# A change to a kernel

A Trainium2 kernel in raw Bass. Each change is traced through the code before it is run; then its result is given, and at the end why.

## The inputs

From the reference program:

~~~python
kernel_name = 'mk_xattn_seq_d2_seqx_r2_97a2a7'
~~~

The reference program's inputs, by name, type and shape:

~~~text
x: float32 [8, 512, 640]
ctx_2048: float32 [8, 77, 1024]
fside_S_0: float32 [512]
L0_xattn_Wq: float32 [640, 640]
L0_xattn_Wk: float32 [640, 1024]
L0_xattn_Wv: float32 [640, 1024]
L0_xattn_Wk_ip: float32 [640, 1024]
L0_xattn_Wv_ip: float32 [640, 1024]
L0_xattn_Wo: float32 [640, 640]
L0_xattn_bo: float32 [640]
L1_xattn_W_q: float32 [640, 640]
L1_xattn_W_k: float32 [1024, 640]
L1_xattn_W_v: float32 [1024, 640]
L1_xattn_W_k_ip: float32 [1024, 640]
L1_xattn_W_v_ip: float32 [1024, 640]
L1_xattn_W_out: float32 [640, 640]
L1_xattn_b_out: float32 [640]
~~~

## The kernel

This version passes the check below. Parts that the changes do not touch are left out, as marked.

~~~python
from contextlib import ExitStack
import concourse.bass as bass
from concourse import mybir
F32 = mybir.dt.float32
F32R = mybir.dt.float32r
I32 = mybir.dt.int32
ALU = mybir.AluOpType
ACT = mybir.ActivationFunctionType
AX = mybir.AxisListType
B, S, C, E_CTX, L = 8, 512, 640, 1024, 77
H = 20
D = C // H
P = 128
N_IP = 4
L_TEXT = L - N_IP
KC = C // P
KE = E_CTX // P
NT = S // P
HG = P // D
G = H // HG
GL = HG * L
SCALE = float(D) ** -0.5
SEM_SCALE = 0.5
EPS = 1e-12
WIN = 96
WIN_IP = WIN + HG * N_IP
E_PAD = WIN - L + 1
E_ROW = NT * GL + E_PAD
TOK = B * L
SLOTS = 10
RSQRT_MAGIC = 0x5F3759DF - (1 << 22)
NEWTON_STEPS = 3
PASSES = ((0, 0), (0, 1), (1, 0))
def program(nc, xT, ctxT, mask, L0_WqT, L0_WkT, L0_WvT, L0_WoT, L0_bo, L1_Wq, L1_Wk, L1_Wv, L1_Wkip, L1_Wvip,
            L1_Wo, L1_bo, outT):
    x1T = nc.dram_tensor("x1T", (B, C, S), F32, kind="Internal").ap()
    keys = [nc.dram_tensor(f"keys{i}", (B, P, 2, G, L), F32, kind="Internal").ap() for i in range(2)]
    values = [nc.dram_tensor(f"values{i}", (TOK, C), F32, kind="Internal").ap() for i in range(2)]
    values_ip = nc.dram_tensor("values_ip", (B * N_IP, C), F32, kind="Internal").ap()
    gram = nc.dram_tensor("gram", (B, L, L), F32, kind="Internal").ap()
    split_weights = [nc.dram_tensor(f"split_weights{i}", (P, 2, KC, C), F32, kind="Internal").ap() for i in range(2)]
    with ExitStack() as ctx:
        sb = lambda name, shape, dt: ctx.enter_context(nc.sbuf_tensor(name, shape, dt))
        wq_hl = sb("wq_hl", [P, 2, KC, C], F32R)
        wo_hl = sb("wo_hl", [P, 2, KC, C], F32R)
        with ExitStack() as early:
            craw = early.enter_context(nc.sbuf_tensor("craw", [P, KE, TOK], F32))
# ... lines 48 to 53 left out
def context_block(nc, ctxT, weights, later_weights, x0, keys, values, values_ip, gram, split_weights, wq_hl, wo_hl, x_hl, craw):
    K0, V0, KIP, VIP, K1, V1 = range(6)
    TB = -(-TOK // P)
    NB_H = B // 2
    HALF = NB_H * L
    NIP = B * N_IP
    KM = (G + 1) // 2
    VC = C // 2
    BANKS = 6
    K_RING = 3
    k_chunks = lambda j: [(j, 0, KM * P), (j, KM * P, C - KM * P)]
    v_chunks = lambda j: [(j, 0, VC), (j, VC, VC)]
    (k0a, k0b), (k1a, k1b) = k_chunks(K0), k_chunks(K1)
    (v0a, v0b), (v1a, v1b), (kipa, kipb), (vipa, vipb) = (v_chunks(j) for j in (V0, V1, KIP, VIP))
    chunks = [k0a, k0b, v0a, kipa, v0b, kipb, vipa, k1a, vipb, k1b, v1a, v1b]
    WQ1, WO1, X0, WQ0, WO0 = "wq1", "wo1", "x0", "wq0", "wo0"
    beside = {k1a: [WQ1], k1b: [WO1], v1a: [X0, WQ0], v1b: [WO0]}
    loads = [chunks[0]]
    for i, chunk in enumerate(chunks):
        loads += chunks[i + 1:i + 2] + beside.get(chunk, [])
    k_parts = lambda load: ((0, KE // 2), (KE // 2, KE)) if load in chunks else ((0, KC // 2 + 1), (KC // 2 + 1, KC))
    ctx_parts = [(0, 0, KE // 2), (0, KE // 2, KE), (1, 0, KE)]
    with ExitStack() as ctx:
        sb = lambda name, shape, dt=F32: ctx.enter_context(nc.sbuf_tensor(name, shape, dt))
        ps = lambda name, shape: ctx.enter_context(nc.psum_tensor(name, shape, F32))
        sem = lambda name: ctx.enter_context(nc.semaphore(name))
# ... lines 80 to 111 left out
        w1_out = [sem(f"w1_out{i}") for i in range(2)]
        def units_of(chunk):
            j, c0, n = chunk
            if j in (K0, K1):
                return [(j, m, h) for h in range(2) for m in range(c0 // P, (c0 + n) // P)]
            return [(j, t, c0) for t in range(1 if j in (KIP, VIP) else TB)]
        units = [u for chunk in chunks for u in units_of(chunk)]
        index = {u: i for i, u in enumerate(units)}
# ... lines 120 to 126 left out
        def read_out(u):
            if u in kindex:
                return k_lo, kindex[u] + 1
            if u[0] == KIP:
                return kip_cp[kip_engine(u)], 1
            return v_cp[vindex[u] % 2], vindex[u] // 2 + 1
        def raw_view(load, q):
            if load in chunks:
                return raw[q % 2][:, 0:KE * load[2]].rearrange("p (k c) -> p k c", k=KE)
            n = S if load == X0 else C
            return raw[q % 2][:, 0:KC * n].rearrange("p (k c) -> p k c", k=KC)
        def split_target(load):
            if load in chunks:
                return whl[chunks.index(load) % 2][:, :, :, 0:load[2]]
            return {WQ1: wq_hl, WO1: wo_hl, X0: x_hl, WQ0: wq_hl, WO0: wo_hl}[load][:]
# ... lines 142 to 144 left out
            def load(q, what, ks=None):
                if what in chunks:
                    j, c0, n = what
                    src = weights[j][:, c0:c0 + n]
                else:
                    src = x0 if what == X0 else later_weights[what]
                dst, src = raw_view(what, q), src.rearrange("(k p) c -> p k c", p=P)
                return pool.dma_start(dst, src) if ks is None else pool.dma_start(dst[:, ks[0]:ks[1]], src[:, ks[0]:ks[1]])
            def load_ctx(i):
                h, k0, k1 = ctx_parts[i]
                pool.dma_start(craw[:, k0:k1, h * HALF:(h + 1) * HALF],
                               ctxT.rearrange("(k p) t -> p k t", p=P)[:, k0:k1, h * HALF:(h + 1) * HALF]).then_inc(ctx_in[i], 16)
# ... lines 157 to 175 left out
        def _(sp):
            def store_k(u):
                i = kindex[u]
                j, m, h = u
                sp.wait_ge(k_lo, i + 1)
                sp.wait_ge(k_hi, i + 1)
                for hl in range(2):
                    sp.dma_start(keys[0 if j == K0 else 1][h * NB_H:(h + 1) * NB_H, :, hl, m, :].rearrange("b p l -> p b l"),
                                 kst[i % K_RING][:, hl, :].bitcast(F32).rearrange("p (b l) -> p b l", l=L)).then_inc(k_out[i % K_RING], 16)
            def store_v(u):
                e, i = vindex[u] % 2, vindex[u] // 2
                j, t, c0 = u
                n = rows_of(j, t)
                sp.wait_ge(v_cp[e], i + 1)
                dst = values_ip if j == VIP else values[0 if j == V0 else 1][t * P:t * P + n, :]
                sp.dma_start(dst[:, c0:c0 + VC], vst[e][i % 2][0:n, :]).then_inc(v_out[e][i % 2], 16)
            for chunk in chunks:
# ... lines 193 to 201 left out
                for i, what in enumerate((WQ1, WO1)):
                    if what in beside.get(chunk, []):
                        sp.wait_ge(w_hi, 2 * loads.index(what) + 2)
                        sp.wait_ge(w_lo, 2 * loads.index(what) + 2)
                        sp.dma_start(split_weights[i], (wq_hl, wo_hl)[i][:].bitcast(F32)).then_inc(w1_out[i], 16)
            for r in range(K_RING):
# ... lines 208 to 215 left out
        def _(act):
            def split_ctx(i):
                h, k0, k1 = ctx_parts[i]
                at = slice(h * HALF, (h + 1) * HALF)
                act.wait_ge(ctx_in[i], 16)
                nc.scalar.activation(chl[:, 0, k0:k1, at], craw[:, k0:k1, at], ACT.Copy).then_inc(c_hi, 1)
            def split(q, part):
                what = loads[q]
                if q == 0:
                    act.wait_ge(first_in[part], 16)
                elif part == 0:
                    act.wait_ge(raw_in[q % 2], 16 * (q // 2 + q % 2))
                if part == 0 and what in chunks and chunks.index(what) >= 2:
                    act.wait_ge(u_ps, jobs_end[chunks[chunks.index(what) - 2]])
                if part == 0 and what == X0:
                    act.wait_ge(g_ps, B)
                    act.wait_ge(c_lo, len(ctx_parts))
                    act.wait_ge(sq_done, 3)
                if part == 0 and what in (WQ0, WO0):
                    act.wait_ge(w1_out[(WQ0, WO0).index(what)], 16)
                k0, k1 = k_parts(what)[part]
                nc.scalar.activation(split_target(what)[:, 0, k0:k1], raw_view(what, q)[:, k0:k1], ACT.Copy).then_inc(w_hi, 1)
            def evac(u):
                act.wait_ge(u_ps, index[u] + 1)
                bank = ups[index[u] % BANKS]
                j = u[0]
                if u in kindex:
                    i = kindex[u]
                    if i >= K_RING:
                        act.wait_ge(k_out[i % K_RING], 32 * (i // K_RING))
                    n = L if j == K0 else L_TEXT
                    nc.scalar.activation(kst[i % K_RING][:, 0, :].rearrange("p (b l) -> p b l", l=L)[:, :, 0:n],
                                         bank[:, 0:HALF].rearrange("p (b l) -> p b l", l=L)[:, :, 0:n],
                                         ACT.Copy).then_inc(k_hi, 1)
                elif j == KIP:
                    nc.scalar.activation(kip[:, u[2]:u[2] + VC], bank[0:NIP, 0:VC], ACT.Copy).then_inc(kip_cp[0], 1)
                else:
                    i, n = vindex[u] // 2, rows_of(j, u[1])
                    if i >= 2:
                        act.wait_ge(v_out[0][i % 2], 16 * (i // 2))
                    nc.scalar.activation(vst[0][i % 2][0:n, :], bank[0:n, 0:VC], ACT.Copy).then_inc(v_cp[0], 1)
            for i in range(2):
                split(0, i)
                split_ctx(i)
            split_ctx(2)
            for i, chunk in enumerate(chunks):
                for what in chunks[i + 1:i + 2] + beside.get(chunk, []):
                    for part in range(2):
                        split(loads.index(what), part)
                for u in units_of(chunk):
                    if u in kindex or u[0] == KIP and kip_engine(u) == 0 or u in vindex and vindex[u] % 2 == 0:
                        evac(u)
                if chunk == v0b:
                    for b in range(B):
                        act.wait_ge(g_ps, b + 1)
                        nc.scalar.activation(gst[:, b, 0:L_TEXT], mps[b % 2][0:L, 0:L_TEXT], ACT.Copy).then_inc(g_cp, 1)
                if chunk == kipb:
                    act.wait_ge(kipT_ps, 1)
                    nc.scalar.activation(kipT[:, 0], mps[1][:, 0:G * NIP].rearrange("p (g t) -> p g t", t=NIP),
                                         ACT.Copy).then_inc(kipT_hi, 1)
        @block.vector
        def _(dve):
            def split_ctx(i):
                h, k0, k1 = ctx_parts[i]
                at = slice(h * HALF, (h + 1) * HALF)
                dve.wait_ge(c_hi, i + 1)
                nc.vector.tensor_tensor(chl[:, 1, k0:k1, at], craw[:, k0:k1, at], chl[:, 0, k0:k1, at].bitcast(F32),
                                        ALU.subtract).then_inc(c_lo, 1)
            def split(q, part):
                what = loads[q]
                dve.wait_ge(w_hi, 2 * q + part + 1)
                k0, k1 = k_parts(what)[part]
                w = split_target(what)
                nc.vector.tensor_tensor(w[:, 1, k0:k1], raw_view(what, q)[:, k0:k1], w[:, 0, k0:k1].bitcast(F32),
                                        ALU.subtract).then_inc(w_lo, 1)
            def evac(u):
                bank = ups[index[u] % BANKS]
                j = u[0]
                if u in kindex:
                    i = kindex[u]
                    _, m, h = u
                    n = L if j == K0 else L_TEXT
                    dve.wait_ge(k_hi, i + 1)
                    view = lambda a: a.rearrange("p (b l) -> p b l", l=L)
                    kv = [view(kst[i % K_RING][:, hl, :]) for hl in range(2)]
                    if j == K1:
                        dve.wait_ge(kipT_lo, 1)
                        for hl in range(2):
                            nc.vector.tensor_copy(
                                kv[hl][:, :, L_TEXT:L],
                                kipT[:, hl, m, h * NB_H * N_IP:(h + 1) * NB_H * N_IP].bitcast(F32).rearrange("p (b n) -> p b n", n=N_IP))
                    nc.vector.tensor_tensor(kv[1][:, :, 0:n], view(bank[:, 0:HALF])[:, :, 0:n],
                                            kv[0][:, :, 0:n].bitcast(F32), ALU.subtract).then_inc(k_lo, 1)
                    return
                dve.wait_ge(u_ps, index[u] + 1)
                if j == KIP:
                    nc.vector.tensor_copy(kip[:, u[2]:u[2] + VC], bank[0:NIP, 0:VC]).then_inc(kip_cp[1], 1)
                else:
                    i, n = vindex[u] // 2, rows_of(j, u[1])
                    if i >= 2:
                        dve.wait_ge(v_out[1][i % 2], 16 * (i // 2))
                    nc.vector.tensor_copy(vst[1][i % 2][0:n, :], bank[0:n, 0:VC]).then_inc(v_cp[1], 1)
            for i in range(2):
                split(0, i)
                split_ctx(i)
            split_ctx(2)
            for i, chunk in enumerate(chunks):
                for what in chunks[i + 1:i + 2] + beside.get(chunk, []):
                    for part in range(2):
                        split(loads.index(what), part)
                if chunk == k0b:
                    dve.wait_ge(c_lo, len(ctx_parts))
                    for hl in range(2):
                        src = chl[:, hl].bitcast(F32).rearrange("p k (b l) -> p k b l", l=L)[:, :, :, L_TEXT:L]
                        nc.vector.tensor_copy(cip[:, hl].rearrange("p k (b n) -> p k b n", n=N_IP), src).then_inc(sq_done, 1)
                    src = craw[:].rearrange("p k (b l) -> p k b l", l=L)[:, :, :, L_TEXT:L]
                    nc.vector.tensor_tensor(cipsq[:].rearrange("p k (b n) -> p k b n", n=N_IP), src, src,
                                            ALU.mult).then_inc(sq_done, 1)
                for u in units_of(chunk):
                    if u in kindex or u[0] == KIP and kip_engine(u) == 1 or u in vindex and vindex[u] % 2 == 1:
                        evac(u)
                if chunk == k0b:
                    dve.wait_ge(norm_ps, 1)
                    nc.vector.tensor_scalar(ripn[:], mps[0][:, 0:NIP], EPS * EPS, None, ALU.max).then_inc(norm_mx, 1)
                if chunk == v0b:
                    dve.wait_ge(norm_r, 1)
                    for b in range(B):
                        dve.wait_ge(g_cp, b + 1)
                        nc.vector.scalar_tensor_tensor(
                            out=gst[:, b, L_TEXT:L], in0=mps[b % 2][0:L, L_TEXT:L], scalar=SEM_SCALE,
                            in1=ripn[0:L, b * N_IP:(b + 1) * N_IP], op0=ALU.mult, op1=ALU.mult).then_inc(g_sc, 1)
                if chunk == kipb:
                    dve.wait_ge(kipT_hi, 1)
# ... lines 349 to 404 left out
def attention_block(nc, xs, split_weights, bias, keys, values, mask, values_ip, gram, wq_hl, wo_hl, x_hl):
    PV_LAG = (6, 7)
    NEWTON = 4 * NEWTON_STEPS
    keys_of = lambda layer: (L, L_TEXT)[layer]
    row_parts = lambda n: [slice(0, n)] if n == L else [slice(0, n - 1), slice(n - 1, n)]
    PARTS = len(row_parts(L_TEXT))
    with ExitStack() as ctx:
        sb = lambda name, shape, dt=F32: ctx.enter_context(nc.sbuf_tensor(f"a_{name}", shape, dt))
        ps = lambda name, shape: ctx.enter_context(nc.psum_tensor(f"a_{name}", shape, F32))
        sem = lambda name: ctx.enter_context(nc.semaphore(f"a_{name}"))
# ... lines 415 to 439 left out
        pT = [sb(f"pT{i}", [P, HG, S]) for i in range(2)]
# ... lines 441 to 443 left out
        o_ps = ps("o_ps", [P, S])
# ... lines 445 to 457 left out
        den_done, rden_done, prob_done = sem("den_done"), sem("rden_done"), sem("prob_done")
        t_ready, t_copied = sem("t_ready"), sem("t_copied")
        pv_ready, o_hi, o_lo = sem("pv_ready"), sem("o_hi"), sem("o_lo")
        y_out = sem("y_out")
        att_done = sem("att_done")
        valip_in, gm_in = sem("valip_in"), sem("gm_in")
        g_ready, prod_done, dot_done, norm_done = sem("g_ready"), sem("prod_done"), sem("dot_done"), sem("norm_done")
        seed_step, newton, dotn_done = sem("seed_step"), sem("newton"), sem("dotn_done")
        ip_step, ip_exp, pip_done = sem("ip_step"), sem("ip_exp"), sem("pip_done")
        it_ready, it_copied = sem("it_ready"), sem("it_copied")
        e_v = [e[:, g, 0:NT * GL].rearrange("p (t h l) -> p t h l", t=NT, h=HG) for g in range(G)]
        xs = [x.rearrange("b (k p) s -> b k p s", p=P) for x in xs]
        def schedule(engine, half):
            half(0, 0, 0, None, 0)
            with engine.Fori(0, (B - 2) // 2) as pair:
                half(2 * pair + 1, 1, 0, 0, 0)
                half(2 * pair + 2, 0, 0, 0, 0)
            half(B - 1, 1, 0, 0, 1)
            half(B, 0, 1, 0, 1)
            with engine.Fori(0, (B - 2) // 2) as pair:
                half(2 * pair + B + 1, 1, 1, 1, 1)
                half(2 * pair + B + 2, 0, 1, 1, 1)
            half(2 * B - 1, 1, 1, 1, None)
            half(2 * B, 0, None, 1, None)
        def of(n, parity, cur, prev, slot, lag, count, stride=1, layers=(0, 1)):
            for back in range(2):
                i, rest = divmod(slot + SLOTS * back - lag, stride)
                layer = prev if back else cur
                if rest == 0 and 0 <= i < count and layer in layers:
                    return n - back, parity ^ back, i, layer
            return None
        def s_unit(*a):
            return of(*a, lag=1, count=2 * G)
        def t_unit(*a):
            return of(*a, lag=4, count=2 * G)
        def pv_unit(*a):
            return of(*a, lag=PV_LAG[0], count=G, stride=2, layers=(0,)) or ip_pv_unit(*a)
        def ip_pv_unit(*a):
            return of(*a, lag=PV_LAG[1], count=G, stride=2, layers=(1,))
        def norm_unit(*a):
            return of(*a, lag=6, count=G, stride=2, layers=(1,))
        def first(m, i=0):
            return isinstance(m, int) and m == 0 and i == 0
        def ring_count(m, par, k):
            return 8 * KC * (m - par) + 16 * ((par * KC + k) // 2 + 1)
        def x_count(m, par, k):
            return ring_count(m, par, k) - 16 * ((KC + 1 - (par * KC + k) % 2) // 2)
        def load_x(sp, m, k, layer, par):
            i = (m - 1) * KC + k
            ring = (par * KC + k) % 2
            if layer == 1:
                sp.wait_ge(out_done[ring], ring_count(m - B, par, k) if isinstance(m, int) else 8 * B * G)
            if not (isinstance(m, int) and i < 2):
                sp.wait_ge(x_hi, i - 1)
                sp.wait_ge(x_lo, i - 1)
            sp.dma_start(xraw[ring][:], xs[layer][m - B * layer, k]).then_inc(x_in[ring], 16)
        def load_res(sp, m, par, c, layer):
            ring = (par * G + c) % 2
            if c >= 2:
                sp.wait_ge(y_out, m * G + c - 1)
            sp.dma_start(res[ring][:], xs[layer][m - B * layer, c]).then_inc(res_in[ring], 16)
        def store_out(sp, m, par, c, layer):
            sp.wait_ge(y_out, m * G + c + 1)
            ring = (par * G + c) % 2
            sp.dma_start(xs[layer + 1][m - B * layer, c], outs[ring][:]).then_inc(out_done[ring], 16)
        def load_w1(sp, i, c):
            sp.wait_ge((qp_ready, op_ready)[i], G * (B - 1) + c + 1)
            cols = slice(c * P, (c + 1) * P)
            sp.dma_start((wq_hl, wo_hl)[i][:, :, :, cols].bitcast(F32), split_weights[i][:, :, :, cols]).then_inc(w1_in[c], 16)
        def load_keys(sp, m, g, layer):
            for j in range(HG):
                rows = slice(j * D, (j + 1) * D)
                sp.dma_start(key_bd[rows, :, g, j * L:(j + 1) * L].bitcast(F32),
                             keys[layer][m - B * layer, rows, :, g, :]).then_inc(key_in[g], 16)
        def load_gram(sp, r):
            for rows in row_parts(L_TEXT):
                sp.dma_start(gm[rows, 0:L], gram[r, rows]).then_inc(gm_in, 16)
        def load_values(sp, m, layer):
            b = m - B * layer
            if isinstance(m, int) and m == B:
                sp.dma_start(val[L_TEXT:L, :], val[WIN - N_IP:WIN, :]).then_inc(val_in, 16)
            for rows in row_parts(keys_of(layer)):
                sp.dma_start(val[rows, :], values[layer].rearrange("(b l) c -> b l c", l=L)[b, rows]).then_inc(val_in, 16)
            if layer == 1:
                vip = values_ip.rearrange("(b n) (g j d) -> b n g j d", n=N_IP, j=HG, d=D)
                for j in range(HG):
                    rows = slice(WIN + j * N_IP, WIN + (j + 1) * N_IP)
                    sp.dma_start(val[rows, :].rearrange("p (g j d) -> p g j d", j=HG, d=D)[:, :, j, :],
                                 vip[b, :, :, j, :]).then_inc(valip_in, 16)
        def values_count(m, layer):
            return 16 * (m + 1) if layer == 0 else 16 * (B + 1) + 16 * PARTS * (m - B + 1)
        def pair_view(u):
            m, par, i, layer = u
            g, tp = divmod(i, 2)
            return e_v[g][:, 2 * tp:2 * tp + 2, :, 0:keys_of(layer)]
        def split_x_lo(pool, n, k, par):
            i = (n - 1) * KC + k
            pool.wait_ge(x_hi, i + 1)
            nc.gpsimd.tensor_tensor(x_hl[:, 1, k, :], xraw[(par * KC + k) % 2][:], x_hl[:, 0, k, :].bitcast(F32),
                                    ALU.subtract).then_inc(x_lo, 1)
        def normalise(pool, m, par, i, layer):
            pool.wait_ge(rden_done, 10 * m + i + 1)
            r = den[:, 1, :].rearrange("p (t h) -> p t h", h=HG)
            v = pair_view((m, par, i, layer))
            nc.gpsimd.tensor_tensor(v, v, r.unsqueeze(3).to_broadcast([P, 2, HG, keys_of(layer)]), ALU.mult).then_inc(prob_done, 1)
        def refine_norm(pool, m, par, g, layer):
            two = (par * G + g) % 2
            i = G * (m - B) + g
            base = NEWTON * i
            pool.wait_ge(seed_step, 3 * i + 3)
            for step in range(NEWTON_STEPS):
                c = base + 4 * step
                if step:
                    pool.wait_ge(newton, c)
                nc.gpsimd.tensor_tensor(yx[two][:], y[two][:], y[two][:], ALU.mult).then_inc(newton, 1)
                pool.wait_ge(newton, c + 1)
                nc.gpsimd.tensor_tensor(yx[two][:], yx[two][:], norm2[two][:], ALU.mult).then_inc(newton, 1)
                pool.wait_ge(newton, c + 2)
                nc.gpsimd.tensor_tensor(yx[two][:], three_halves[:], yx[two][:], ALU.subtract).then_inc(newton, 1)
                pool.wait_ge(newton, c + 3)
                nc.gpsimd.tensor_tensor(y[two][:], y[two][:], yx[two][:], ALU.mult).then_inc(newton, 1)
            pool.wait_ge(newton, base + NEWTON)
            pool.wait_ge(dot_done, HG * i + HG)
            for h in range(HG):
                last = nc.gpsimd.tensor_tensor(dot[two][:, h], dot[two][:, h], y[two][:, h].unsqueeze(2).to_broadcast([P, NT, N_IP]),
                                               ALU.mult)
            last.then_inc(dotn_done, 1)
        block = ctx.enter_context(nc.Block())
        @block.sync
        def _(sp):
# ... lines 588 to 595 left out
            sp.dma_start(mask_c[:], mask).then_inc(small_in, 16)
            def half(n, par, cur, prev, nxt):
                has_cur, has_prev, more = cur is not None, prev is not None, nxt is not None
                for slot in range(SLOTS):
# ... lines 600 to 634 left out
        def _(pool):
            for zeros in (val, gm):
                nc.gpsimd.memset(zeros[:], 0.0).then_inc(zeroed, 1)
            nc.gpsimd.memset(three_halves[:], 1.5).then_inc(consts, 1)
            nc.gpsimd.memset(pip[:, :, 0:WIN], 0.0).then_inc(consts, 1)
            nc.gpsimd.memset(ident[:], 0.0).then_inc(ident_0, 1)
            pool.wait_ge(ident_0, 1)
            nc.gpsimd.affine_select(out=ident[:], in_=ident[:], compare_op=ALU.not_equal, fill=1.0, base=0,
                                    pattern=[[-1, P]], channel_multiplier=1).then_inc(consts, 1)
            nc.gpsimd.memset(e[:, :, NT * GL:E_ROW], 0.0).then_inc(consts, 1)
            def half(n, par, cur, prev, nxt):
                for slot in range(SLOTS):
                    a = (n, par, cur, prev, slot)
                    if u := norm_unit(*a):
                        refine_norm(pool, *u)
                    if u := s_unit(*a):
                        normalise(pool, *u)
                    if (u := of(*a, lag=6, count=G, stride=2, layers=(0,))) and isinstance(u[0], int) and u[0] == B - 1:
                        pool.wait_ge(t_ready, 10 * u[0] + 2 * u[2] + 2)
                        nc.gpsimd.memset(e_v[u[2]][:, :, :, L_TEXT:L], 1.0).then_inc(ones_set, 1)
                    if slot >= 5 and nxt is not None:
                        split_x_lo(pool, n + 1, slot - 5, 1 - par)
            schedule(pool, half)
        @block.scalar
        def _(act):
            def split_x_hi(n, k, par):
                ring = (par * KC + k) % 2
                act.wait_ge(x_in[ring], x_count(n, par, k))
                if k == 0:
                    act.wait_ge(qp_ready, G * n)
                nc.scalar.activation(x_hl[:, 0, k, :], xraw[ring][:], ACT.Copy).then_inc(x_hi, 1)
            def half(n, par, cur, prev, nxt):
                has_cur, has_prev, more = cur is not None, prev is not None, nxt is not None
                for slot in range(SLOTS):
                    a = (n, par, cur, prev, slot)
                    if u := of(*a, lag=5, count=2 * G, layers=(1,)):
                        copy_dot(*u, 1)
                    ipu = ip_pv_unit(*a)
                    if not ipu and (u := pv_unit(*a)):
                        evac_o(*u)
                    u = t_unit(*a)
                    if u:
                        m, mp, i, _ = u
                        g, hp = divmod(i, 2)
                        act.wait_ge(t_ready, 10 * m + i + 1)
                        buf = pT[(mp * G + g) % 2]
                        nc.scalar.activation(buf[0:WIN, 2 * hp:2 * hp + 2, :], t_ps[0:WIN], ACT.Copy).then_inc(t_copied, 1)
                    if ipu:
                        act.wait_ge(it_ready, G * (ipu[0] - B) + ipu[2] + 1)
                        nc.scalar.activation(pT[(ipu[1] * G + ipu[2]) % 2][WIN:WIN_IP, :, :],
                                             o_ps[WIN:WIN_IP, :].unsqueeze(1).to_broadcast([HG * N_IP, HG, S]),
                                             ACT.Copy).then_inc(it_copied, 1)
                    if v := s_unit(*a):
                        m, mp, i, layer = v
                        act.wait_ge(sub_done, 10 * m + i + 1)
                        if layer == 1:
                            g, tp = divmod(i, 2)
                            nc.scalar.activation(att[:, g, 2 * tp:2 * tp + 2],
                                                 s_ps[:, :, 0:GL].rearrange("p b (h l) -> p b h l", l=L)[:, :, :, L_TEXT:L],
                                                 ACT.Copy).then_inc(att_done, 1)
                        nc.scalar.activation(pair_view(v), pair_view(v), ACT.Exp, scale=SCALE).then_inc(exp_done, 1)
                    if ipu:
# ... lines 697 to 699 left out
                    if slot < G and has_cur:
                        act.wait_ge(qp_ready, G * n + slot + 1)
                        nc.scalar.activation(q_hl[:, 0, slot, :], proj_ps[slot % 2][:], ACT.Copy).then_inc(q_hi, 1)
                    if slot >= G and more:
                        split_x_hi(n + 1, slot - G, 1 - par)
                    if v := norm_unit(*a):
                        m, _, g, _ = v
                        act.wait_ge(ip_step, 5 * (G * (m - B) + g) + 3)
                        nc.scalar.activation(fused[:], fused[:], ACT.Exp).then_inc(ip_exp, 1)
            def copy_dot(m, mp, i, layer, hh):
                g, hp = divmod(i, 2)
                r = m - B
                act.wait_ge(prod_done, 20 * r + 2 * i + hh + 1)
                if hp == 0 and hh == 0 and not (isinstance(r, int) and G * r + g < 2):
                    act.wait_ge(ip_step, 5 * (G * r + g - 2) + 1)
                nc.scalar.activation(dot[(mp * G + g) % 2][:, 2 * hp + hh], prod[hh][:, :, L_TEXT:L], ACT.Copy).then_inc(dot_done, 1)
            def evac_o(m, mp, g, layer):
                act.wait_ge(pv_ready, G * m + g + 1)
                nc.scalar.activation(o_hl[mp][:, 0, g, :], o_ps[:], ACT.Copy).then_inc(o_hi, 1)
            schedule(act, half)
        @block.vector
        def _(dve):
            for g in range(G):
                nc.vector.memset(key_bd[:, :, g].bitcast(F32), 0.0).then_inc(keys_zeroed, 1)
            def split_o_lo(m, mp, g, layer):
                dve.wait_ge(o_hi, G * m + g + 1)
                nc.vector.tensor_tensor(o_hl[mp][:, 1, g, :], o_ps[:], o_hl[mp][:, 0, g, :].bitcast(F32),
                                        ALU.subtract).then_inc(o_lo, 1)
            def softmax_front(m, mp, i, layer):
                g, tp = divmod(i, 2)
                LT = keys_of(layer)
                src = s_ps[:, :, 0:GL].rearrange("p b (h l) -> p b h l", l=L)[:, :, :, 0:LT]
                mx = row_max[:].rearrange("p (t h) -> p t h", h=HG)
                dve.wait_ge(s_ready, 10 * m + i + 1)
                nc.vector.tensor_reduce(mx, src, AX.X, ALU.max).then_inc(max_done, 1)
                dve.wait_ge(max_done, 10 * m + i + 1)
                nc.vector.tensor_tensor(pair_view((m, mp, i, layer)), src, mx.unsqueeze(3).to_broadcast([P, 2, HG, LT]),
                                        ALU.subtract).then_inc(sub_done, 1)
            def key_sums(m, mp, i, layer):
                c = 10 * m + i + 1
                dve.wait_ge(exp_done, c)
                nc.vector.tensor_reduce(den[:, 0, :].rearrange("p (t h) -> p t h", h=HG), pair_view((m, mp, i, layer)),
                                        AX.X, ALU.add).then_inc(den_done, 1)
            def key_sums_inverse(m, mp, i, layer):
                c = 10 * m + i + 1
                if not (isinstance(m, int) and c == 1):
                    dve.wait_ge(prob_done, c - 1)
                dve.wait_ge(den_done, c)
                nc.vector.reciprocal(den[:, 1, :], den[:, 0, :]).then_inc(rden_done, 1)
            def context_norm(m, mp, i, layer, hh):
                g, hp = divmod(i, 2)
                h = 2 * hp + hh
                r = m - B
                c = 20 * r + 2 * i + hh + 1
                dve.wait_ge(g_ready, c)
                if hp == 0 and hh == 0 and not (isinstance(r, int) and G * r + g < 2):
                    dve.wait_ge(newton, NEWTON * (G * r + g - 1))
                if not (isinstance(r, int) and c < 3):
                    dve.wait_ge(norm_done, c - 2)
                    dve.wait_ge(dot_done, c - 2)
                nc.vector.tensor_tensor(prod[hh][:], g_ps[:, :, 0:L], e_v[g][:, :, h, :], ALU.mult).then_inc(prod_done, 1)
                dve.wait_ge(prod_done, c)
                nc.vector.tensor_reduce(norm2[(mp * G + g) % 2][:, h, :], prod[hh][:, :, 0:L_TEXT], AX.X, ALU.add).then_inc(norm_done, 1)
            def norm_seed(m, mp, g, layer):
# ... lines 764 to 766 left out
                dve.wait_ge(norm_done, HG * (G * r + g) + HG)
                nc.vector.tensor_scalar(norm2[two][:], norm2[two][:], EPS * EPS, 0.5, ALU.max, ALU.mult).then_inc(seed_step, 1)
                if not (isinstance(r, int) and G * r + g < 2):
                    dve.wait_ge(dotn_done, G * r + g - 1)
# ... lines 771 to 776 left out
            def ip_front(m, mp, g, layer):
                two = (mp * G + g) % 2
                r = m - B
                c = 5 * (G * r + g)
                dve.wait_ge(dotn_done, G * r + g + 1)
                dve.wait_ge(att_done, 10 * r + 2 * g + 2)
                for t in range(NT):
                    last = nc.vector.scalar_tensor_tensor(out=fused[:, t], in0=att[:, g, t], scalar=SCALE, in1=dot[two][:, :, t, :],
                                                          op0=ALU.mult, op1=ALU.add)
                last.then_inc(ip_step, 1)
                dve.wait_ge(ip_step, c + 1)
                nc.vector.tensor_reduce(ip_max[:], fused[:], AX.X, ALU.max).then_inc(ip_step, 1)
                dve.wait_ge(ip_step, c + 2)
                nc.vector.tensor_tensor(fused[:], fused[:], ip_max[:].unsqueeze(3).to_broadcast([P, NT, HG, N_IP]),
                                        ALU.subtract).then_inc(ip_step, 1)
            def ip_back(m, mp, g, layer):
# ... lines 793 to 803 left out
                if not first(r, g):
                    dve.wait_ge(it_ready, G * r + g)
                nc.vector.tensor_tensor(pip[:, :, WIN:WIN_IP].rearrange("p t (h n) -> p t h n", n=N_IP), fused[:],
                                        ip_den[:].unsqueeze(3).to_broadcast([P, NT, HG, N_IP]),
                                        ALU.mult).then_inc(pip_done, 1)
            def half(n, par, cur, prev, nxt):
                has_cur, has_prev, more = cur is not None, prev is not None, nxt is not None
                for slot in range(SLOTS):
                    a = (n, par, cur, prev, slot)
                    ipu = ip_pv_unit(*a)
                    if u := of(*a, lag=5, count=2 * G, layers=(1,)):
                        context_norm(*u, 1)
                    if u := norm_unit(*a):
                        norm_seed(*u)
                    su = s_unit(*a)
                    if su:
                        softmax_front(*su)
                    if not ipu and (u := pv_unit(*a)):
                        split_o_lo(*u)
                    if su:
                        key_sums(*su)
                    u = of(*a, lag=4, count=2 * G, layers=(1,))
                    if u and not ipu:
                        context_norm(*u, 0)
                    if su:
                        key_sums_inverse(*su)
                    if ipu:
                        split_o_lo(*ipu)
                        if u:
                            context_norm(*u, 0)
                    if v := norm_unit(*a):
                        ip_front(*v)
                    if slot < G and has_cur:
                        dve.wait_ge(q_hi, G * n + slot + 1)
                        nc.vector.tensor_tensor(q_hl[:, 1, slot, :], proj_ps[slot % 2][:], q_hl[:, 0, slot, :].bitcast(F32),
                                                ALU.subtract).then_inc(q_lo, 1)
                    if slot >= G and has_prev:
                        m, mp, c = n - 1, 1 - par, slot - G
                        ring = (mp * G + c) % 2
# ... lines 843 to 848 left out
                        nc.vector.scalar_tensor_tensor(out=outs[ring][:], in0=proj_ps[slot % 2][:],
                                                       scalar=bias_c[:, prev, c:c + 1], in1=res[ring][:], op0=ALU.add, op1=ALU.add).then_inc(y_out, 1)
                    if v := norm_unit(*a):
                        ip_back(*v)
            schedule(dve, half)
        @block.tensor
        def _(pe):
            def scores(m, mp, i, layer):
                g, tp = divmod(i, 2)
                c = 10 * m + i
                pe.wait_ge(q_lo, G * m + g + 1)
                if tp == 0:
                    pe.wait_ge(key_in[g], 16 * HG * (m + 1))
                if layer == 1 and not first(m - B, i):
                    pe.wait_ge(att_done, c - 10 * B)
                elif not first(m, i):
                    pe.wait_ge(sub_done, c)
                for b in range(2):
                    t = 2 * tp + b
                    for a, w in PASSES:
                        mm = nc.tensor.matmul(s_ps[:, b, 0:GL], q_hl[:, a, g, t * P:(t + 1) * P], key_bd[:, w, g, :],
                                              start=(a == w == 0), stop=(a == 1))
                mm.then_inc(s_ready, 1)
            def transposes(m, mp, i, layer):
                g, hp = divmod(i, 2)
                c = 10 * m + i
                if hp == 0:
                    pe.wait_ge(prob_done, 10 * m + 2 * g + 2)
                    if isinstance(m, int) and m == B:
                        pe.wait_ge(ones_set, g + 1 if g < 2 else G)
                if not (isinstance(m, int) and c == 0):
                    pe.wait_ge(t_copied, c)
                if first(m, i):
                    pe.wait_ge(consts, 4)
                for hh in range(2):
                    for t in range(NT):
                        at = t * GL + (2 * hp + hh) * L
                        mm = nc.tensor.transpose(t_ps[0:WIN, hh, t * P:(t + 1) * P], e[:, g, at:at + WIN], ident[:])
                mm.then_inc(t_ready, 1)
            def gram_product(m, mp, i, layer, hh):
                g, hp = divmod(i, 2)
                r = m - B
                c = 20 * r + 2 * i + hh
                if hh == 0:
                    pe.wait_ge(t_copied, 10 * m + i + 1)
                    if i == 0:
                        pe.wait_ge(gm_in, 16 * PARTS * (r + 1))
                if not first(r, c):
                    pe.wait_ge(prod_done, c)
                buf = pT[(mp * G + g) % 2]
                for t in range(NT):
                    mm = nc.tensor.matmul(g_ps[:, t, :], buf[0:WIN, 2 * hp + hh, t * P:(t + 1) * P], gm[0:WIN, :],
                                          start=(t == 0), stop=(t == NT - 1), skip_group_check=True)
                mm.then_inc(g_ready, 1)
            def transpose_ip(m, mp, g, layer):
                pe.wait_ge(pip_done, 2 * (G * (m - B) + g) + 2)
                pe.wait_ge(o_lo, G * m + g)
                for t in range(NT):
                    mm = nc.tensor.transpose(o_ps[0:WIN_IP, t * P:(t + 1) * P], pip[:, t, :], ident[:])
                mm.then_inc(it_ready, 1)
            def values_product(m, mp, g, layer):
                pe.wait_ge(t_copied, 10 * m + 2 * g + 2)
                if g == 0:
                    pe.wait_ge(val_in, values_count(m, layer))
                if layer == 1:
                    if g == 0:
                        pe.wait_ge(valip_in, 16 * HG * (m - B + 1))
                    pe.wait_ge(it_copied, G * (m - B) + g + 1)
                elif not first(m, g):
                    pe.wait_ge(o_lo, G * m + g)
                buf = pT[(mp * G + g) % 2]
                rows = (WIN, WIN_IP)[layer]
                for h in range(HG):
                    at = g * P + h * D
                    mm = nc.tensor.matmul(o_ps[h * D:(h + 1) * D, :], val[0:rows, at:at + D], buf[0:rows, h, :],
                                          start=True, stop=True, tile_position=(0, h * D))
                mm.then_inc(pv_ready, 1)
            def project(bank, w, rhs, c, ks, k_of=KC):
                for k in ks:
                    for a, b in PASSES:
                        mm = nc.tensor.matmul(bank[:], w[:, a, k, c * P:(c + 1) * P], rhs[:, b, k, :],
                                              start=(k == 0 and a == b == 0), stop=(k == k_of - 1 and a == 1))
                return mm
            def half(n, par, cur, prev, nxt):
                has_cur, has_prev, more = cur is not None, prev is not None, nxt is not None
                for slot in range(SLOTS):
                    a = (n, par, cur, prev, slot)
                    ipu = ip_pv_unit(*a)
                    if not ipu and (u := pv_unit(*a)):
                        values_product(*u)
                    tu = t_unit(*a)
                    gu = tu if tu and tu[3] == 1 else None
                    if tu:
                        transposes(*tu)
                    if u := s_unit(*a):
                        scores(*u)
                    if ipu:
                        transpose_ip(*ipu)
                    q, o = slot < G and has_cur, slot >= G and has_prev
                    bank = proj_ps[slot % 2]
                    if q:
                        if slot == 0:
                            if not first(n):
                                pe.wait_ge(x_lo, KC * n)
                        if isinstance(n, int) and n == B:
                            pe.wait_ge(w1_in[slot], 16)
                        if slot >= 2:
# ... lines 956 to 958 left out
                    elif o:
                        if slot == G:
                            pe.wait_ge(o_lo, G * n - prev)
                        if slot < G + 2:
                            if has_cur:
                                pe.wait_ge(q_lo, G * n + slot - 1)
                        else:
                            pe.wait_ge(y_out, G * (n - 1) + slot - G - 1)
                        if prev == 1:
                            pe.wait_ge(w1_in[slot - G], 32)
                        args = (bank, wo_hl, o_hl[1 - par], slot - G)
                        ready = op_ready
                    at = (KC + 1) // 2
                    if q or o:
                        project(*args, range(at))
                    if gu:
                        gram_product(*gu, 0)
                    if ipu:
                        values_product(*ipu)
                    if q or o:
                        if o and slot == G and prev == 1:
                            project(*args, range(at, KC - 1))
                            pe.wait_ge(o_lo, G * n)
                            at = KC - 1
                        project(*args, range(at, KC)).then_inc(ready, 1)
                    if gu:
                        gram_product(*gu, 1)
            schedule(pe, half)
def kernel(**inputs):
    import numpy as np
    import concourse.bacc as bacc
    from concourse.bass_utils import run_bass_kernel_spmd
    a = {k: np.asarray(v) for k, v in inputs.items()}
    arrays = {
        "xT": a["x"].transpose(0, 2, 1),
        "ctxT": a["ctx_2048"].reshape(TOK, E_CTX).T,
        "mask": a["fside_S_0"].reshape(NT, P).T,
        "L0_WqT": a["L0_xattn_Wq"].T,
        "L0_WkT": a["L0_xattn_Wk"].T,
        "L0_WvT": a["L0_xattn_Wv"].T,
        "L0_WoT": a["L0_xattn_Wo"].T,
        "L0_bo": a["L0_xattn_bo"].reshape(KC, P).T,
        "L1_Wq": a["L1_xattn_W_q"],
        "L1_Wk": a["L1_xattn_W_k"],
        "L1_Wv": a["L1_xattn_W_v"],
        "L1_Wkip": a["L1_xattn_W_k_ip"],
        "L1_Wvip": a["L1_xattn_W_v_ip"],
        "L1_Wo": a["L1_xattn_W_out"],
        "L1_bo": a["L1_xattn_b_out"].reshape(KC, P).T,
    }
    arrays = {k: np.ascontiguousarray(v) for k, v in arrays.items()}
    nc = bacc.Bacc("TRN2", target_bir_lowering=False, num_devices=1)
    args = {k: nc.dram_tensor(k, v.shape, mybir.dt.from_np(v.dtype), kind="ExternalInput").ap() for k, v in arrays.items()}
    out = nc.dram_tensor("outT", (B, C, S), F32, kind="ExternalOutput").ap()
    program(nc, outT=out, **args)
    r = run_bass_kernel_spmd(nc, [arrays], core_ids=[0])
    return r.results[0]["outT"].transpose(0, 2, 1)
~~~

## The check

Each version is built for the chip and then run in the instruction-level simulator with its race detector on. The run must end, and the outputs must be finite and agree with the reference within bounds. A version can fail by a data race, a semaphore race, a deadlock, NaN or inf, wrong values, a read of memory that it has not written, or a refusal by the build. The simulator fills memory that was never written with NaN and refuses most reads of bytes that still belong to an earlier tile. The race detector takes semaphore waits and drains, with what follows from them, as order. Queue order serves between TensorE's matmuls and transposes, except in the row-tile case below; on another engine it does not order a compute instruction's write after an earlier compute instruction's read, whatever the distance. It also counts as data races, when nothing orders them, two engines on one PSUM bank and 32-partition quadrant, reads included; two matmuls from different row tiles of one tiling mode into one bank and quadrant; and two Pool instructions in which different Q7 cores both read or both write the same 16 partitions, the cores being counted from each operand's start partition. A wait on an engine's compute instruction covers its earlier compute instructions. Most reads of SBUF or PSUM bytes last written under another tensor's name are refused, padding included.

## Change 1, to the kernel above

~~~diff
--- before.py
+++ after.py
@@ -67,7 +67,7 @@
     (v0a, v0b), (v1a, v1b), (kipa, kipb), (vipa, vipb) = (v_chunks(j) for j in (V0, V1, KIP, VIP))
     chunks = [k0a, k0b, v0a, kipa, v0b, kipb, vipa, k1a, vipb, k1b, v1a, v1b]
     WQ1, WO1, X0, WQ0, WO0 = "wq1", "wo1", "x0", "wq0", "wo0"
-    beside = {k1a: [WQ1], k1b: [WO1], v1a: [X0, WQ0], v1b: [WO0]}
+    beside = {v0a: [WQ1], v0b: [WO1], k1a: [X0, WQ0], k1b: [WO0]}
     loads = [chunks[0]]
     for i, chunk in enumerate(chunks):
         loads += chunks[i + 1:i + 2] + beside.get(chunk, [])
@@ -258,11 +258,16 @@
                 split(0, i)
                 split_ctx(i)
             split_ctx(2)
+            def split_both(what):
+                for part in range(2):
+                    split(loads.index(what), part)
             for i, chunk in enumerate(chunks):
-                for what in chunks[i + 1:i + 2] + beside.get(chunk, []):
-                    for part in range(2):
-                        split(loads.index(what), part)
-                for u in units_of(chunk):
+                for what in chunks[i + 1:i + 2]:
+                    split_both(what)
+                for n, u in enumerate(units_of(chunk)):
+                    if n == 3:
+                        for what in beside.get(chunk, []):
+                            split_both(what)
                     if u in kindex or u[0] == KIP and kip_engine(u) == 0 or u in vindex and vindex[u] % 2 == 0:
                         evac(u)
                 if chunk == v0b:
@@ -319,10 +324,12 @@
                 split(0, i)
                 split_ctx(i)
             split_ctx(2)
+            def split_both(what):
+                for part in range(2):
+                    split(loads.index(what), part)
             for i, chunk in enumerate(chunks):
-                for what in chunks[i + 1:i + 2] + beside.get(chunk, []):
-                    for part in range(2):
-                        split(loads.index(what), part)
+                for what in chunks[i + 1:i + 2]:
+                    split_both(what)
                 if chunk == k0b:
                     dve.wait_ge(c_lo, len(ctx_parts))
                     for hl in range(2):
@@ -331,7 +338,10 @@
                     src = craw[:].rearrange("p k (b l) -> p k b l", l=L)[:, :, :, L_TEXT:L]
                     nc.vector.tensor_tensor(cipsq[:].rearrange("p k (b n) -> p k b n", n=N_IP), src, src,
                                             ALU.mult).then_inc(sq_done, 1)
-                for u in units_of(chunk):
+                for n, u in enumerate(units_of(chunk)):
+                    if n == 3:
+                        for what in beside.get(chunk, []):
+                            split_both(what)
                     if u in kindex or u[0] == KIP and kip_engine(u) == 1 or u in vindex and vindex[u] % 2 == 1:
                         evac(u)
                 if chunk == k0b:
@@ -464,7 +474,8 @@
         g_ready, prod_done, dot_done, norm_done = sem("g_ready"), sem("prod_done"), sem("dot_done"), sem("norm_done")
         seed_step, newton, dotn_done = sem("seed_step"), sem("newton"), sem("dotn_done")
         ip_step, ip_exp, pip_done = sem("ip_step"), sem("ip_exp"), sem("pip_done")
-        it_ready, it_copied = sem("it_ready"), sem("it_copied")
+        it_ready = sem("it_ready")
+        it_copied = [sem(f"it_copied{i}") for i in range(2)]
         e_v = [e[:, g, 0:NT * GL].rearrange("p (t h l) -> p t h l", t=NT, h=HG) for g in range(G)]
         xs = [x.rearrange("b (k p) s -> b k p s", p=P) for x in xs]
         def schedule(engine, half):
@@ -560,6 +571,9 @@
             r = den[:, 1, :].rearrange("p (t h) -> p t h", h=HG)
             v = pair_view((m, par, i, layer))
             nc.gpsimd.tensor_tensor(v, v, r.unsqueeze(3).to_broadcast([P, 2, HG, keys_of(layer)]), ALU.mult).then_inc(prob_done, 1)
+        def pip_rows(m, mp, g, layer, two):
+            return (pT[(mp * G + g) % 2][WIN:WIN_IP, 2 * two:2 * two + 2, :],
+                    o_ps[WIN:WIN_IP, :].unsqueeze(1).to_broadcast([HG * N_IP, 2, S]))
         def refine_norm(pool, m, par, g, layer):
             two = (par * G + g) % 2
             i = G * (m - B) + g
@@ -667,8 +681,6 @@
                 has_cur, has_prev, more = cur is not None, prev is not None, nxt is not None
                 for slot in range(SLOTS):
                     a = (n, par, cur, prev, slot)
-                    if u := of(*a, lag=5, count=2 * G, layers=(1,)):
-                        copy_dot(*u, 1)
                     ipu = ip_pv_unit(*a)
                     if not ipu and (u := pv_unit(*a)):
                         evac_o(*u)
@@ -679,11 +691,11 @@
                         act.wait_ge(t_ready, 10 * m + i + 1)
                         buf = pT[(mp * G + g) % 2]
                         nc.scalar.activation(buf[0:WIN, 2 * hp:2 * hp + 2, :], t_ps[0:WIN], ACT.Copy).then_inc(t_copied, 1)
+                    if v := of(*a, lag=5, count=2 * G, layers=(1,)):
+                        copy_dot(*v, 1)
                     if ipu:
                         act.wait_ge(it_ready, G * (ipu[0] - B) + ipu[2] + 1)
-                        nc.scalar.activation(pT[(ipu[1] * G + ipu[2]) % 2][WIN:WIN_IP, :, :],
-                                             o_ps[WIN:WIN_IP, :].unsqueeze(1).to_broadcast([HG * N_IP, HG, S]),
-                                             ACT.Copy).then_inc(it_copied, 1)
+                        nc.scalar.activation(*pip_rows(*ipu, 0), ACT.Copy).then_inc(it_copied[0], 1)
                     if v := s_unit(*a):
                         m, mp, i, layer = v
                         act.wait_ge(sub_done, 10 * m + i + 1)
@@ -820,17 +832,17 @@
                         softmax_front(*su)
                     if not ipu and (u := pv_unit(*a)):
                         split_o_lo(*u)
+                    if ipu:
+                        dve.wait_ge(it_ready, G * (ipu[0] - B) + ipu[2] + 1)
+                        nc.vector.tensor_copy(*pip_rows(*ipu, 1)).then_inc(it_copied[1], 1)
                     if su:
                         key_sums(*su)
-                    u = of(*a, lag=4, count=2 * G, layers=(1,))
-                    if u and not ipu:
+                    if u := of(*a, lag=4, count=2 * G, layers=(1,)):
                         context_norm(*u, 0)
                     if su:
                         key_sums_inverse(*su)
                     if ipu:
                         split_o_lo(*ipu)
-                        if u:
-                            context_norm(*u, 0)
                     if v := norm_unit(*a):
                         ip_front(*v)
                     if slot < G and has_cur:
@@ -913,7 +925,8 @@
                 if layer == 1:
                     if g == 0:
                         pe.wait_ge(valip_in, 16 * HG * (m - B + 1))
-                    pe.wait_ge(it_copied, G * (m - B) + g + 1)
+                    for engine in range(2):
+                        pe.wait_ge(it_copied[engine], G * (m - B) + g + 1)
                 elif not first(m, g):
                     pe.wait_ge(o_lo, G * m + g)
                 buf = pT[(mp * G + g) % 2]
@@ -942,8 +955,6 @@
                         transposes(*tu)
                     if u := s_unit(*a):
                         scores(*u)
-                    if ipu:
-                        transpose_ip(*ipu)
                     q, o = slot < G and has_cur, slot >= G and has_prev
                     bank = proj_ps[slot % 2]
                     if q:
@@ -970,7 +981,11 @@
                         ready = op_ready
                     at = (KC + 1) // 2
                     if q or o:
-                        project(*args, range(at))
+                        project(*args, range(1))
+                    if ipu:
+                        transpose_ip(*ipu)
+                    if q or o:
+                        project(*args, range(1, at))
                     if gu:
                         gram_product(*gu, 0)
                     if ipu:
@@ -978,10 +993,12 @@
                     if q or o:
                         if o and slot == G and prev == 1:
                             project(*args, range(at, KC - 1))
+                            if gu:
+                                gram_product(*gu, 1)
                             pe.wait_ge(o_lo, G * n)
                             at = KC - 1
                         project(*args, range(at, KC)).then_inc(ready, 1)
-                    if gu:
+                    if gu and not (o and slot == G and prev == 1):
                         gram_product(*gu, 1)
             schedule(pe, half)
 def kernel(**inputs):
~~~

### Trace

1. The diff, hunk by hunk.
- `beside` moves: `WQ1` to `v0a`, `WO1` to `v0b`, `X0` and `WQ0` to `k1a`, `WO0` to `k1b`. This reorders `loads` and touches `raw`, `raw_in`, `w_hi`, `w_lo`, `w1_out`, `wq_hl`, `wo_hl`, `x_hl`.
- ScalarE context loop: the `beside` splits are issued before unit 3 of their chunk.
- VectorE context loop: the same, in two hunks.
- `it_copied` becomes two semaphores.
- New `pip_rows`: output `pT[..][WIN:WIN_IP, 2*two:2*two+2, :]`, input `o_ps[WIN:WIN_IP, :]` broadcast.
- ScalarE `half`: `copy_dot(.., 1)` moves after the `t_ps` copy; the image-row copy covers heads 0 and 1 and increments `it_copied[0]`.
- VectorE `half`: a new `tensor_copy` for heads 2 and 3 increments `it_copied[1]`; `context_norm(*u, 0)` always precedes `key_sums_inverse`.
- `values_product` waits on both `it_copied`.
- TensorE `half`: `transpose_ip` moves between `project(range(1))` and `project(range(1, at))`; `gram_product(*gu, 1)` moves earlier when `o and slot == G and prev == 1`.

2. Constants: D = 32, HG = 4, G = 5, KC = 5, KE = 8, WIN = 96, WIN_IP = 112, TB = ceil(616/128) = 5, KM = 3, `at` = 3.

3. New `loads`: 0 k0a, 1 k0b, 2 v0a, 3 kipa, 4 WQ1, 5 v0b, 6 kipb, 7 WO1, 8 vipa, 9 k1a, 10 vipb, 11 k1b, 12 X0, 13 WQ0, 14 v1a, 15 v1b, 16 WO0. Is the split order still the `loads` order, as `dve.wait_ge(w_hi, 2 * q + part + 1)` needs? At chunk v0a both engines split kipa (3), then at `n == 3` WQ1 (4). At k1a: vipb, which is `chunks[8]`. That disagrees with the list: vipb is appended at i = 7 (k1a), so the tail is 9 k1a, 10 vipb, 11 X0, 12 WQ0, 13 k1b, 14 v1a, 15 WO0, 16 v1b. With that correction the splits follow the index order. Unit counts are v0a 5, v0b 5, k1a 6, k1b 4, so `n == 3` occurs in each chunk.

4. The X0 split on ScalarE waits `g_ps >= B`, `c_lo >= 3`, `sq_done >= 3`. `sq_done` reaches 3 at chunk k0b. ScalarE has already waited `g_ps >= b + 1` for b up to 7 at v0b, earlier than k1a, so this wait is met. The WQ0 split waits `w1_out[0] >= 16`; the store is issued at v0a after `w_hi, w_lo >= 10`. WO0 waits for the store at v0b, after `w_hi, w_lo >= 16`. Both stores come from earlier chunks, so no cycle appears here. Whether `x_hl` shares bytes with `craw` or `chl`, and where the sync and Pool queues place these DMAs, lies in lines left out.

5. Legality of the new operands. `pip_rows` gives output [16, 2, 512] fp32 in SBUF from partition 96 and input [16, 2, 512] with a zero step in dim 1, from `o_ps` partition 96. Partitions come from dim 0, there is one PSUM input, and VectorE may read PSUM. The bytes read are written by `transpose_ip` into `o_ps[0:WIN_IP, ...]`, and `it_ready` covers them. The two outputs are disjoint head ranges of `pT`.

6. Do the two copies meet on one bank and quadrant? `o_ps` is [128, 512] fp32, 2 KiB per partition, one bank. Both copies read partitions 96 to 111, quadrant 3. First `ipu`: lag 7, stride 2, n = 8, slot 7, i = 0, unit (8, 0, 0, 1). ScalarE runs `act.wait_ge(it_ready, 1)` and then its copy. VectorE runs `dve.wait_ge(it_ready, 1)` and then its copy. The same increment releases both.

7. Is the VectorE copy ordered after ScalarE's? Its earlier waits in slot 7: `context_norm(.., 1)` waits `g_ready`, `norm_done`, `dot_done >= c - 2` and its own `prod_done`; `softmax_front` waits `s_ready`, `max_done`. For the lag-5 unit i = 2, c = 6, so `dot_done >= 4`; that comes from a `copy_dot` of i = 1, issued in slot 6, before ScalarE's image copy. `s_ready` comes from `scores`, which TensorE issues before `transpose_ip`, and ScalarE's copy follows `it_ready`. VectorE does not wait on `it_copied[0]`. The first wait on later ScalarE work is `exp_done` in `key_sums`, which stands after the copy.

8. Is the ScalarE copy ordered after VectorE's? Before it ScalarE waits `t_ready >= 84` (t unit i = 3), `prod_done >= 6` in `copy_dot`, and `it_ready`. `prod_done` 6 comes from `context_norm(.., 1)` at the top of VectorE's slot 7, ahead of the new copy. The next wait, `sub_done`, stands after ScalarE's copy, and its producer precedes the VectorE copy as well. ScalarE never waits on `it_copied[1]`. Neither read is ordered against the other. The Trainium skill's page "PSUM — Partial Sum Buffer" reports that a ScalarE read and a VectorE read of one bank and quadrant collide, and the check counts such a pair as a data race. It recurs for every layer-1 unit, up to (15, g = 4) at `it_ready` 40.

9. Could a deadlock stop the run before that pair? In slot 7 of n = 8, `transpose_ip` needs `pip_done >= 2` from `ip_back` in slot 6 and `o_lo >= 40` from the last layer-0 unit, both earlier. `ip_front` in slot 6 needs `dotn_done`, `att_done >= 2`, none of which depends on slot 7. So `it_ready` reaches 1 and both copies issue.

10. The rest of that slot. TensorE: `gram_product(i = 3, 0)` has c = 6 and waits `t_copied >= 84`, `prod_done >= 6`; then `values_product` waits both `it_copied >= 1`; then `gram_product(.., 1)` waits `prod_done >= 7`. VectorE: copy, `key_sums` (`exp_done`, produced after ScalarE's copy), `context_norm(i = 3, 0)` with c = 7 waiting `g_ready >= 7` and `dot_done >= 5` from slot 6, then `split_o_lo` waiting `o_hi`. Each producer precedes its waiter. The overwrite of `o_ps` by `values_product` is closed by the two `it_copied` waits.

11. Slot 5 with `prev == 1`, n = 9: `ipu` is the back unit (5 + 10 − 7 = 8, g = 4). `gram_product(*gu, 1)` now precedes `pe.wait_ge(o_lo, G * n)`; it needs `prod_done` from `context_norm(.., 0)`, which VectorE now issues before `split_o_lo`. The orders agree. `transpose_ip` inside an open `project` group writes `o_ps`, a different tensor from `proj_ps`.

12. Weighing. The context reorder shows no fault in the printed lines, though its aliasing and DMA placement are not printed; an earlier hang or stale read there remains possible. The unordered ScalarE and VectorE reads of `o_ps` quadrant 3 hold on every schedule, first at n = 8, slot 7. The forecast is a data race by PSUM bank conflict.

Verdict before the run: it fails with a data race (chance of passing: 3 in 100).

### Result

The version failed with a data race.

~~~text
PsumBankConflict: PSUM bank conflict (core 0): DVE READ(a_o_ps) and the earlier Activation READ(a_o_ps) both use PSUM bank 6, partitions 96-127, and nothing orders them: the earlier instruction is Activation instruction #389 and engine DVE is only synchronized with Activation instructions through #386.
Prior Instruction I-4968 : ACT Activation wait:S[a_it_ready]>=1 out=[dt.float32@a_pT0_set+196608:[[2048, 16], [1, 1024]]] in=[dt.float32@a_o_ps_set+49152:[[512, 16], [0, 2], [1, 512]], 0, 1, 0] func=ActivationFunctionType.Copy  update:S[a_it_copied0]++1
Current Instruction I-6544 : DVE TensorCopy wait:S[a_it_ready]>=1 out=[dt.float32@a_pT0_set+197632:[[2048, 16], [1, 1024]]] in=[dt.float32@a_o_ps_set+49152:[[512, 16], [0, 2], [1, 512]]]  update:S[a_it_copied1]++1
~~~

## Trying a fix

Steps 6 to 8 found it: both copies wait only on `a_it_ready`, so DVE I-6544 and Activation #389 read `a_o_ps`, bank 6, partitions 96-127, unordered; DVE is synchronized only through #386. The VectorE copy needs a wait on ScalarE's `it_copied[0]`, which also carries `it_ready`.

~~~diff
--- before.py
+++ after.py
@@ -834,5 +834,5 @@
                         split_o_lo(*u)
                     if ipu:
-                        dve.wait_ge(it_ready, G * (ipu[0] - B) + ipu[2] + 1)
+                        dve.wait_ge(it_copied[0], G * (ipu[0] - B) + ipu[2] + 1)
                         nc.vector.tensor_copy(*pip_rows(*ipu, 1)).then_inc(it_copied[1], 1)
                     if su:
~~~

Each unit's wait reaches its own ScalarE copy, which followed `it_ready`, so both the transposes and the read are ordered before the VectorE copy. ScalarE's copy needs only `t_ready`, `prod_done` and `it_ready`, whose producers precede the new wait, and `exp_done` is still waited for later, so no cycle appears. A later fault hidden by the first, in the moved gram products or the left-out `copy_dot` lines, is the remaining risk, and a modest one. Chance of passing: 87 in 100.

The patched version passed the check.

The run confirms that the wait on `it_copied[0]` orders the two reads of `o_ps`, and that no further fault shows in the simulator; the patched version was not run on a chip. The patch cures the fault. It gives up only the overlap of the two image-row copies; the split of heads and both semaphores stay. The context reorder and the moved gram products passed only together with it, so no run proves them alone.

## Why change 1 failed

The rule comes from the check and from the Trainium skill's page "PSUM — Partial Sum Buffer", which agree: two engines on one bank and quadrant collide, reads against reads included. The original kernel had one reader for the image rows, and its other two-engine read of `o_ps` is ordered by `dve.wait_ge(o_hi, ...)` in `split_o_lo`.

A chip would be exposed to the fault: that page reports error status 1004 and wrong read data when such reads overlap (not run on a chip here).

The trace in hindsight. Step 6 decided it; steps 7 and 8 showed neither read ordered. Step 3's first list ("11 k1b, 12 X0, 13 WQ0" and "15 v1b, 16 WO0") was false and was corrected there: X0 is 11, WQ0 12, k1b 13, WO0 15, v1b 16. Step 7's "from a `copy_dot` of i = 1, issued in slot 6" rests partly on left-out lines: the fourth `dot_done` increment is `copy_dot(.., 1)` of i = 1 in slot 6 only if the left-out `copy_dot(.., 0)` calls alternate with it. Steps 4, 9 and 10 also rested partly on left-out lines. The patched version keeps the context reorder and the TensorE order, so those doubts close for the simulator.

To carry over. When a PSUM evacuation is split between ScalarE and VectorE, check the bank and 32-partition quadrant that each one reads. If they match, the two accesses must be ordered, for example by a wait of one engine on the other's completion semaphore or by a chain of waits that implies it. A shared wait on the producer does not order them. The same holds for any two engines that access one bank and quadrant, whether they read or write.
